# A change to a kernel

A Trainium2 kernel in raw Bass. Each change is traced through the code before it is run; then its result is given, and at the end why.

## The inputs

From the reference program:

~~~python
kernel_name = 'mk_early_fusion_d2_tok_img768_r4_1d703c'
~~~

The reference program's inputs, by name, type and shape:

~~~text
x: float32 [32, 3, 128, 128]
txt: float32 [32, 32, 192]
L0_tok_weight: float32 [192, 3, 16, 16]
L0_tok_move_bias: float32 [3]
L0_attn_Wq: float32 [192, 192]
L0_attn_bq: float32 [192]
L0_attn_Wk: float32 [192, 192]
L0_attn_bk: float32 [192]
L0_attn_Wv: float32 [192, 192]
L0_attn_bv: float32 [192]
L0_attn_Wo: float32 [192, 192]
L0_attn_bo: float32 [192]
L0_ffn_slots: float32 [64, 192]
L0_ffn_scale: float32 [64]
L0_ffn_fc1_weight: float32 [64, 192, 768]
L0_ffn_fc1_bias: float32 [64, 768]
L0_ffn_fc2_weight: float32 [64, 768, 192]
L0_ffn_fc2_bias: float32 [64, 192]
L0_ffn_norm_weight: float32 [192]
L1_attn_Wq: float32 [192, 192]
L1_attn_Wk: float32 [192, 192]
L1_attn_Wv: float32 [192, 192]
L1_ffn_Wr: float32 [192, 8]
L1_ffn_W1: float32 [8, 192, 768]
L1_ffn_b1: float32 [8, 768]
L1_ffn_W2: float32 [8, 768, 192]
L1_ffn_b2: float32 [8, 192]
~~~

## The kernel

This version passes the check below. Parts that the changes do not touch are left out, as marked.

~~~python
from contextlib import ExitStack
import itertools
import math
import numpy as np
import concourse.bass as bass
from concourse import mybir
F32 = mybir.dt.float32
BF16 = mybir.dt.bfloat16
F32R = mybir.dt.float32r
ALU = mybir.AluOpType
ACT = mybir.ActivationFunctionType
AX = mybir.AxisListType
B = 32
T_IMG, T_TXT = 64, 32
T = T_IMG + T_TXT
D = 192
HALF = D // 2
PATCH, CIN = 16, 3
KP = CIN * PATCH * PATCH
KC = KP // 128
NH, DH = 12, 16
HH = NH // 2
HPAD = 32
# ... lines 24 to 26 left out
def slot_rows():
    rows = np.arange(NS)
# ... lines 29 to 33 left out
NS = 64
F = 768
FC = F // 128
GS = 8
NGR = NS // GS
SC = 4
SH = NS // 2
KQ = D // 64
UNIT = 2 * KQ * F
NU = 7
PER = 4
NE = 8
NW1, NW2K = NE * F, NE * D
NW2 = FC * NW2K
# ... lines 48 to 58 stand in the diff
    eng.wait_ge(sem, b * per + per)
def reused(eng, sem, b, depth, per=1):
    if not isinstance(b, int) or b >= depth:
        eng.wait_ge(sem, b * per - (depth - 1) * per)
def steps(eng, n, stages, unroll=UNROLL, depth=UNROLL):
    last = max(lag for _, lag in stages)
    first = -(-(last + depth) // unroll) * unroll
    for t in range(first):
        for stage, lag in stages:
# ... lines 68 to 75 left out
        for stage, lag in stages:
# ... lines 77 to 80 left out
        for stage, lag in stages:
# ... lines 82 to 95 left out
def build(nc, A):
    with ExitStack() as ctx:
        g = Prog(nc)
        def sem(name):
            return ctx.enter_context(nc.semaphore(name))
        def sb(name, shape, dt=F32):
            return ctx.enter_context(nc.sbuf_tensor(name, shape, dt))
# ... lines 103 to 109 stand in the diff
        g.nmr = sb("nmr", [T, B])
        g.lnt = sb("lnt", [T, 4, B])
        g.late = sb("late", [128, 6 * D + 4 * D + T + 2 * NE])
        g.a1 = dict(zip(("wqkv", "cos", "sin", "nsin", "mask", "wr"),
                        carve(g.late, ([HALF, 2, 3 * D], [T, 2 * D], [T, D], [T, D], [T, T], [HALF, 2, NE]))))
        g.s_a1, g.s_means = sem("s_a1"), sem("s_means")
        NF = NU - 2
        assert NW + NW2K == NF * UNIT and 4 * NW2K == B * D
        held = ExitStack()
        g.flat = held.enter_context(nc.sbuf_tensor("flat", [128, NF * UNIT + B * D], F32))
        g.ring = [g.flat[:, u * UNIT:(u + 1) * UNIT] for u in range(NF)]
        g.h = g.flat[0:T, NF * UNIT:].rearrange("p (b d) -> p b d", d=D)
# ... lines 122 to 127 stand in the diff
        with ExitStack() as lists:
            def small(name, shape):
                return lists.enter_context(nc.sbuf_tensor(name, shape, F32))
            with ExitStack() as layer0:
                def small0(name, shape):
                    return layer0.enter_context(nc.sbuf_tensor(name, shape, F32))
# ... lines 134 to 137 left out
                with ExitStack() as weights:
                    def weight(name, shape):
                        return weights.enter_context(nc.sbuf_tensor("a_" + name, shape, F32))
# ... lines 141 to 150 left out
                soft_moe(nc, A, g)
            g.clear_sems()
            held.close()
            expert_weights(nc, g, held)
            g.lg = small("t_lg", [T, B, NE])
            g.colsum = small("t_colsum", [T, NE])
            g.iota, g.padrow = small("iota", [128, 128]), small("padrow", [128, 2])
            g.before, g.tokid = small("before", [T, T]), small("tokid", [T, B])
            g.s_rw = g.phase_sem("s_rw")
            attention1(nc, A, g)
            route(nc, A, g)
        expert_tiles(nc, A, g)
        held.close()
def carve(whole, shapes):
    at = 0
    for rows, *rest in shapes:
        size = math.prod(rest)
        part = whole[0:rows, at:at + size]
        yield part if len(rest) == 1 else part.rearrange("p (a b) -> p a b", a=rest[0]) if len(rest) == 2 else (
            part.rearrange("p (a b c) -> p a b c", a=rest[0], b=rest[1]))
        at += size
def layernorm_scale(eng_v, eng_s, g, s):
    st = g.stats
    mean, half_diff, var, sq = (g.lnt[:, i, :] for i in range(4))
    if eng_v is not None:
        v = eng_v
        v.tensor_tensor(mean, st[:, :, 1], st[:, :, 4], ALU.add).then_inc(s, 1)
        v.tensor_tensor(half_diff, st[:, :, 1], st[:, :, 4], ALU.subtract).then_inc(s, 1)
# ... lines 179 to 192 left out
def expert_weights(nc, g, held):
    def halves(name, shape):
        return held.enter_context(nc.sbuf_tensor("w_" + name, shape, F32R))
    names = ("a", "b", *range(FC))
    size = {n: NW1 if n in ("a", "b") else NW2K for n in names}
# ... lines 198 to 214 stand in the diff
        if gr + 1 < NGR:
            pairs.append((gr + 1, 0))
        pairs.append((gr, 2))
    return [(gr, part + i) for gr, part in pairs for i in range(2)]
ORDER = use_order()
TURN = {unit: u for u, unit in enumerate(ORDER)}
def load_unit(sp, A, g, u):
    gr, part = ORDER[u]
# ... lines 223 to 231 left out
def load_attention0(sp, A, g):
    w = g.a0
    sp.dma_start(w["sl"][:, :], A["slots"]).then_inc(g.s_slw, 16)
    sp.dma_start(w["sl_scale"][:, :], A["slot_scale"].unsqueeze(1)).then_inc(g.s_slw, 16)
    sp.dma_start(g.nw[:, :], A["norm_w"].unsqueeze(0).broadcast_to([T, D])).then_inc(g.s_slw, 16)
# ... lines 237 to 243 left out
def attention0(nc, A, g):
    CH = 4
    NQ = B // CH
    NU_ROWS = 12
    LAG = 5
    LAST = B + LAG + 5
    NTOKI = B * T_IMG
    CHT = 512
    NCH = NTOKI // CHT
    TPC = CHT // 128
    SPC = CHT // T_IMG
    with ExitStack() as ctx:
        def sem(name):
            return g.phase_sem("a_" + name)
        def sb(name, shape, dt=F32):
            return ctx.enter_context(nc.sbuf_tensor("a_" + name, shape, dt))
# ... lines 260 to 264 left out
        last = g.ring[NU - 2]
# ... lines 266 to 294 left out
        s_x = [sem(f"x{c}") for c in range(NCH)]
# ... lines 296 to 300 left out
        s_xn, s_bo, s_xTp, s_xTs, s_qp, s_kp, s_vp, s_qs, s_ks, s_vs = (
            sem(n) for n in ("xn", "bo", "xTp", "xTs", "qp", "kp", "vp", "qs", "ks", "vs"))
        s_sc, s_mx, s_sub, s_exp, s_sum = (sem(n) for n in ("sc", "mx", "sub", "exp", "sum"))
# ... lines 304 to 332 left out
        def wide(small, n):
            return small.unsqueeze(2).broadcast_to([small.shape[0], small.shape[1], n])
# ... lines 335 to 394 left out
            def add_bias(b):
                pool.wait_ge(s_xn, b + 1)
                pool.tensor_tensor(g.h[:, b, :], g.h[:, b, :], bo[:, :], ALU.add).then_inc(s_bo, 1)
# ... lines 398 to 490 left out
                def stage(b):
                    act.wait_ge(s_pTp, b * NG + r + 1)
                    if b >= 1:
                        act.wait_ge(s_oTp, b)
                    act.activation(pT[:, r, :, :], bank_pT(b, r).rearrange("p (h t) -> p h t", t=T), ACT.Copy).then_inc(s_pTs, 1)
# ... lines 496 to 768 left out
            def turn(r):
                def stage(b):
                    if r == 0:
                        pe.wait_ge(s_exp, b + 1)
                    if b == B - 1:
                        pe.wait_ge(s_pTs, b * NG)
                    elif b or r:
                        pe.wait_ge(s_pTs, b * NG + r)
                    for j in range(HG):
                        mm = pe.transpose(bank_pT(b, r)[:, j * T:(j + 1) * T], p[:, b % 2, r * HG + j, :], g.ident[0:T, 0:T])
                    mm.then_inc(s_pTp, 1)
                return stage
# ... lines 781 to 895 left out
        def sb(name, shape, dt=F32):
            return ctx.enter_context(nc.sbuf_tensor("m_" + name, shape, dt))
# ... lines 898 to 900 left out
def slot_ffn(nc, A, g):
    with ExitStack() as ctx:
        def sem(name):
            return g.phase_sem("f_" + name)
        def sb(name, shape, dt=F32):
            return ctx.enter_context(nc.sbuf_tensor("f_" + name, shape, dt))
        NCK = 2 * FC
        N2 = F // 2
        hid = sb("hid", [128, 2, F])
# ... lines 910 to 916 left out
        s_b1, s_b2, s_h1, s_hid_a, s_hid_v, s_hTp, s_hb, s_gelu, s_y2p, s_y2s = (
            sem(n) for n in ("b1", "b2", "h1", "hid_a", "hid_v", "hTp", "hb", "gelu", "y2p", "y2s"))
        b_h = [[g.ps[:, 2 * n + r, 0:N2] for r in range(2)] for n in range(2)]
        b_hT = [g.ps[:, 4 + q, :] for q in range(3)]
        b_y = g.ps[:, 7, 0:2 * D].rearrange("p (m d) -> p m d", m=4)
# ... lines 922 to 974 left out
            def add_bias(gr):
                for q in range(3):
                    v.wait_ge(s_hTp, 3 * gr + q + 1)
                    if gr >= 1:
                        v.wait_ge(s_y2p, 2 * gr)
                    v.tensor_tensor(hT[:, 4 * q:4 * q + 4, :].rearrange("p k (c b) -> p k c b", c=SC),
                                    b_hT[q].rearrange("p (k c b) -> p k c b", k=4, c=SC),
                                    b1[:, gr, 4 * q:4 * q + 4, :].unsqueeze(3).broadcast_to([128, 4, SC, B]),
                                    ALU.add).then_inc(s_hb, 1)
# ... lines 984 to 999 left out
        def _(pe):
# ... lines 1001 to 1004 left out
            def first(gr):
                w1 = [landed(gr, i).rearrange("p (c k f) -> p c k f", c=2, k=KQ) for i in range(2)]
                if gr >= 1:
                    pe.wait_ge(s_hid_a, 2 * gr)
                    pe.wait_ge(s_hid_v, 2 * gr)
                for n in range(2):
                    for k in range(KQ):
                        for c in range(SC):
                            for r in range(2):
                                rows = slice(64 * r, 64 * r + 64)
                                mm = pe.matmul(b_h[n][r][B * c:B * (c + 1), :], g.yT[rows, k, SC * gr + c, :],
                                               w1[c // 2][rows, c % 2, k, n * N2:(n + 1) * N2],
                                               start=(k == 0), stop=(k == KQ - 1), tile_position=(64 * r, B * c))
                    mm.then_inc(s_h1, 1)
            def turn(gr):
                pe.wait_ge(s_hid_a, 2 * gr + 2)
                pe.wait_ge(s_hid_v, 2 * gr + 2)
                for q in range(3):
                    if gr >= 1:
                        pe.wait_ge(s_hb, 3 * (gr - 1) + q + 1)
                    for m in range(4):
                        r, k = (4 * q + m) // FC, (4 * q + m) % FC
                        mm = pe.transpose(b_hT[q][:, 128 * m:128 * (m + 1)], hid[:, r, 128 * k:128 * (k + 1)], g.ident[:, :])
                    mm.then_inc(s_hTp, 1)
            def second(gr):
                for r in range(2):
                    w2 = landed(gr, 2 + r).rearrange("p (c k d) -> p c k d", c=SC, k=FC)
                    pe.wait_ge(s_gelu, 3 * gr + 2 + r)
                    if gr >= 1:
                        pe.wait_ge(s_y2s, gr)
                    for j in range(2):
                        for k in range(FC):
                            for quad in range(4):
                                c, half = 2 * j + quad % 2, quad // 2
                                mm = pe.matmul(b_y[32 * quad:32 * quad + 32, 2 * r + j, :],
                                               hT[:, FC * r + k, B * c:B * (c + 1)],
                                               w2[:, c, k, half * HALF:(half + 1) * HALF], start=(k == 0),
                                               stop=(k == FC - 1), tile_position=(0, 32 * quad))
                    mm.then_inc(s_y2p, 1)
# ... lines 1044 to 1051 left out
            for part, bank in enumerate(b_mean):
                at = 2 * D * part
# ... lines 1054 to 1056 left out
def attention1(nc, A, g):
    with ExitStack() as ctx:
        def sem(name):
            return g.phase_sem("b_" + name)
        def sb(name, shape, dt=F32):
            return ctx.enter_context(nc.sbuf_tensor("b_" + name, shape, dt))
# ... lines 1063 to 1074 left out
        s_keep, s_hTp, s_hTs, s_gp, s_gs, s_ones = (
            sem(n) for n in ("keep", "hTp", "hTs", "gp", "gs", "ones"))
        (s_xTp, s_xTs, s_qk, s_v, s_vs, s_ra, s_rot, s_rTp, s_rTs, s_sc, s_msk, s_mx, s_nm, s_exp, s_rs,
         s_pTp, s_pTs, s_o, s_res, s_st, s_ln) = (sem(n) for n in (
             "xTp", "xTs", "qk", "v", "vs", "ra", "rot", "rTp", "rTs", "sc", "msk", "mx", "nm", "exp", "rs",
             "pTp", "pTs", "o", "res", "st", "ln"))
        b_x = g.ps[0:HALF, 0, 0:2 * T].rearrange("p (k t) -> p k t", k=2)
# ... lines 1082 to 1087 left out
        b_hT = g.ps[0:HALF, 7, 0:2 * T].rearrange("p (k t) -> p k t", k=2)
# ... lines 1089 to 1093 left out
        PART = 8
        s_cmm, s_cres, s_cst, s_lnv, s_lnl, s_lnr, s_csp, s_css, s_wc = (
            sem(n) for n in ("cmm", "cres", "cst", "lnv", "lnl", "lnr", "csp", "css", "wc"))
        block = ctx.enter_context(nc.Block())
        @block.sync
        def _(sp):
            sp.wait_ge(s_cmm, B)
            sp.dma_start(g.iota[:, :], A["iota"]).then_inc(g.s_rw, 16)
            sp.dma_start(g.padrow[:, :], A["padrow"]).then_inc(g.s_rw, 16)
# ... lines 1103 to 1108 stand in the diff
                v.wait_ge(s_cmm, b + 1)
                two = g.h[:, b, :].rearrange("p (two d) -> p two d", two=2)
                v.tensor_tensor(two, g.ps[0:T, 2 * (b % NB):2 * (b % NB) + 2, 0:HALF], two, ALU.add).then_inc(s_cres, 1)
# ... lines 1112 to 1114 left out
            def variance(c):
                part = slice(c * PART, (c + 1) * PART)
# ... lines 1117 to 1119 left out
                v.tensor_tensor(half_diff, st[:, :, 1], st[:, :, 4], ALU.subtract).then_inc(s_lnv, 1)
# ... lines 1121 to 1126 left out
            def rotate(b, i):
# ... lines 1128 to 1132 left out
                scale = g.rstd[:, bass.ds(b, 1)]
# ... lines 1134 to 1174 left out
        def _(pool):
# ... lines 1176 to 1187 left out
            def split_low(b, i):
                n = b - SPLIT_AT
                if 0 <= n < len(g.pieces):
                    _, full, hi, lo = g.pieces[n]
# ... lines 1192 to 1251 left out
        def _(pe):
            for b in range(B):
                if b >= NB:
                    pe.wait_ge(s_cres, b - NB + 1)
                for half in range(2):
                    rows = slice(NS * half, NS * half + NS)
# ... lines 1258 to 1298 left out
            def turn_h(b, i):
# ... lines 1300 to 1304 left out
                mm.then_inc(s_hTp, 1)
# ... lines 1306 to 1320 left out
def route(nc, A, g):
    with ExitStack() as ctx:
        def sem(name):
            return g.phase_sem("r1_" + name)
        def sb(name, shape, dt=F32):
            return ctx.enter_context(nc.sbuf_tensor("r1_" + name, shape, dt))
        iota, padrow, before, tokid = g.iota, g.padrow, g.before, g.tokid
        ones = sb("ones", [T, 256])
        m = sb("m", [T, 2, B])
# ... lines 1330 to 1336 stand in the diff
        place = sb("place", [T, 2, B])
        tile = sb("tile", [T, 2, B])
        row = sb("row", [T, 2, B])
        NP = 8
        PART = NPAIR // NP
        b1s = sb("b1s", [128, NE * F // 128])
        b1_hi = sb("b1_hi", [128, NE * F // 128], F32R)
        b1_lo = sb("b1_lo", [128, NE * F // 128], F32R)
        s_b1, s_b1h, s_b1l = sem("b1"), sem("b1h"), sem("b1l")
        ohp = sb("ohp", [T, 2, PART, 128], F32R)
# ... lines 1347 to 1353 stand in the diff
        MAGIC = 1.5 * 2 ** 23
        b_intra = g.ps[0:T, 0, 0:256].rearrange("p (e b) -> p e b", e=NE)
        b_cnt = g.ps[0:T, 1, 0:256].rearrange("p (e b) -> p e b", e=NE)
        b_list = g.ps[:, 2, 0:4 * NTILES].rearrange("p (c n) -> p c n", c=4)
        block = ctx.enter_context(nc.Block())
        @block.sync
        def _(sp):
            sp.dma_start(A["out"][0:NTOK, :].rearrange("(b t) d -> t b d", t=T), g.h[:, :, :]).then_inc(s_h, 16)
            sp.dma_start(b1s[:, :], A["moe_b1"].rearrange("e (q f) -> (e q) f", f=NE * F // 128)).then_inc(s_b1, 16)
            sp.wait_ge(s_zero, 1)
            sp.dma_start(A["out"][NTOK:NTOK + 128, :], zero[:, 0:D]).then_inc(s_tab, 16)
            sp.dma_start(A["xtab"][NTOK:NTOK + 128, :], zero[:, :]).then_inc(s_tab, 16)
            rows = A["xtab"][0:NTOK, :].rearrange("(b t) d -> t b d", t=T)
            for q in range(4):
                sp.wait_ge(s_norm, (q + 1) * B // 4)
                part = slice(q * B // 4, (q + 1) * B // 4)
                sp.dma_start(rows[:, part, 0:D], g.h[:, part, :]).then_inc(s_tab, 16)
                sp.dma_start(rows[:, part, D:DX], g.h[:, part, 2 * 64:D]).then_inc(s_tab, 16)
            sp.wait_ge(s_tab, 10 * 16)
            sp.wait_ge(g.s_b1r, 32)
        @block.gpsimd
        def _(pool):
            pool.memset(ones[:, :], 1.0).then_inc(s_ones, 1)
            pool.memset(zero[:, :], 0.0).then_inc(s_zero, 1)
# ... lines 1378 to 1387 stand in the diff
                pool.wait_ge(s_occ, q + 1)
                occ = info[:, q % 2, :, 0, :].bitcast(F32)
                cols = slice(PART * (q % half), PART * (q % half) + PART)
                pool.tensor_tensor(info[:, q % 2, :, 1, :], occ, tokid[:, cols].unsqueeze(2).broadcast_to([T, PART, NTILES]),
                                   ALU.mult).then_inc(s_info, 1)
                pool.tensor_tensor(info[:, q % 2, :, 3, :], occ, c_lo[:, q // half, cols].bitcast(F32).unsqueeze(
                    2).broadcast_to([T, PART, NTILES]), ALU.mult).then_inc(s_info, 1)
        @block.scalar
        def _(act):
# ... lines 1397 to 1399 left out
            act.activation(b1_hi[:, :], b1s[:, :], ACT.Copy).then_inc(s_b1h, 1)
            act.wait_ge(s_h, 16)
            with act.Fori(0, B // UNROLL) as j:
                for i in range(UNROLL):
                    hb = g.h[:, bass.ds(j * UNROLL + i, 1), :]
                    act.activation(hb, hb, ACT.Identity, scale=g.rstd[:, bass.ds(j * UNROLL + i, 1)],
                                   bias=g.nmr[:, bass.ds(j * UNROLL + i, 1)]).then_inc(s_norm, 1)
            act.wait_ge(s_tab, 10 * 16)
            for _, full, hi, _ in g.late_pieces:
                act.activation(hi, full, ACT.Copy).then_inc(g.s_hi, 1)
        @block.vector
        def _(v):
            done = [0]
            def link(ins):
                done[0] += 1
                ins.then_inc(s_v, 1)
                v.wait_ge(s_v, done[0])
            def wide(x, n):
                return x.unsqueeze(2).broadcast_to([x.shape[0], x.shape[1], n])
# ... lines 1419 to 1434 left out
            v.tensor_tensor(ex[:, :], m[:, 1, :], m[:, 0, :], ALU.subtract).then_inc(s_d, 1)
# ... lines 1436 to 1444 left out
            upto_, n_, tiles, ctiles, shift = (e8[:, i, :] for i in range(5))
            start = e8[:, 5, :]
            link(v.tensor_copy(upto_, cum[:, :, B - 1]))
# ... lines 1448 to 1459 stand in the diff
            for k in range(2):
                link(v.tensor_tensor(key[:, :, :], pos[:, :, :].rearrange("p e b -> p b e"), oh[:, k, :, :], ALU.mult))
                link(v.tensor_reduce(place[:, k, :], key[:, :, :], AX.X, ALU.add))
# ... lines 1463 to 1469 left out
            v.tensor_tensor(c_lo[:, :, :], c[:, :, :], c_hi[:, :, :].bitcast(F32), ALU.subtract).then_inc(s_clo, 1)
            for q in range(NP):
                cols = slice(PART * q, PART * q + PART)
                if q >= 2:
                    v.wait_ge(s_part, q - 1)
                v.tensor_tensor(info[:, q % 2, :, 0, :], iota[0:T, 0:NTILES].unsqueeze(1).broadcast_to([T, PART, NTILES]),
                                wide(flat(tile)[:, cols], NTILES), ALU.is_equal).then_inc(s_occ, 1)
                v.tensor_tensor(ohp[:, q % 2, :, :], iota[0:T, :].unsqueeze(1).broadcast_to([T, PART, 128]),
                                wide(flat(row)[:, cols], 128), ALU.is_equal).then_inc(s_ohp, 1)
# ... lines 1479 to 1486 stand in the diff
            link(v.tensor_copy(lst[:, 0, :], b_list[:, 0, :]))
            link(v.scalar_tensor_tensor(lst[:, 1, :], lst[:, 0, :], padrow[:, 1:2], b_list[:, 1, :], ALU.mult, ALU.add))
            link(v.tensor_scalar(g.idx[:, :], lst[:, 1, :], padrow[:, 0:1], None, ALU.add))
            link(v.tensor_copy(g.cw[:, :], b_list[:, 2, :]))
            link(v.tensor_tensor(g.cw[:, :], b_list[:, 3, :], g.cw[:, :], ALU.add))
        @block.tensor
        def _(pe):
            pe.wait_ge(s_both, 1)
# ... lines 1495 to 1497 left out
            for q in range(NP):
                pe.wait_ge(s_ohp, 2 * q + 2)
                pe.wait_ge(s_info, 2 * q + 2)
                for j in range(PART):
                    mm = pe.matmul(b_list, ohp[:, q % 2, j, :], info[:, q % 2, j, :, :], start=(q == 0 and j == 0),
                                   stop=(q == NP - 1 and j == PART - 1))
                mm.then_inc(s_list if q == NP - 1 else s_part, 1)
def expert_tiles(nc, A, g):
    with ExitStack() as ctx:
        def sem(name):
# ... lines 1508 to 1548 stand in the diff
                if t == NX - 1:
                    for n in on_pool:
# ... lines 1551 to 1585 stand in the diff
                v.wait_ge(g.s_hi, n_early + n + 1)
                _, full, hi, lo = g.late_pieces[n]
                v.tensor_tensor(lo, full, hi.bitcast(F32), ALU.subtract).then_inc(s_lo_v, 1)
# ... lines 1589 to 1670 stand in the diff
    xs = np.zeros_like(x)
    xs[:, :, 1:, 1:] = x[:, :, :-1, :-1]
# ... lines 1673 to 1676 left out
    q = {
# ... lines 1678 to 1680 left out
        "tok_move": np.tile(a["L0_tok_move_bias"], KP // CIN).reshape(KC, 128).T,
# ... lines 1682 to 1689 left out
    rows = slot_rows()
# ... lines 1691 to 1703 left out
    q["causal"] = np.where(np.tril(np.ones((T, T), bool)), 0.0, -1e30).astype(np.float32)
    q["a1_wqkv"] = np.concatenate([a["L1_attn_Wq"], a["L1_attn_Wk"], a["L1_attn_Wv"]], 1)
    q.update({"moe_wr": a["L1_ffn_Wr"], "moe_b1": a["L1_ffn_b1"], "moe_b2": a["L1_ffn_b2"]})
    w1, w2 = a["L1_ffn_W1"].transpose(1, 0, 2).reshape(D, NW1), a["L1_ffn_W2"]
    q["moe_w"] = np.concatenate([w1[:128], np.concatenate([w1[128:], w1[128:]], 0),
                                 w2.reshape(NE, FC, 128, D).transpose(2, 1, 0, 3).reshape(128, NW2)], 1)
    q["iota"] = np.tile(np.arange(128, dtype=np.float32), (128, 1))
    pad = NTOK + np.arange(128, dtype=np.float32)
    q["padrow"] = np.stack([pad, -pad], 1)
    q["before"] = np.triu(np.ones((T, T), np.float32), 1)
    q["tokid"] = (np.arange(T)[:, None] + T * np.arange(B)[None, :]).astype(np.float32)
    wo = np.zeros((2, HG, 2, DH, D), np.float32)
    heads = a["L0_attn_Wo"].reshape(NH, DH, D)
    for r in range(NG):
        for s in range(HG):
            wo[r // 2, s, r % 2] = heads[head_at(r, s)]
    q["a0_wo"] = wo.reshape(2 * 128, D)
    return {k: np.ascontiguousarray(v) for k, v in q.items()}
def declare(nc, arrays):
    A = {k: nc.dram_tensor(f"in_{k}", v.shape, mybir.dt.from_np(v.dtype), kind="ExternalInput").ap()
# ... lines 1724 to 1729 stand in the diff
    from concourse.bass_utils import run_bass_kernel_spmd as run
    arrays = lay_out(inputs)
# ... lines 1732 to 1735 left out
~~~

## The check

Each version is built for the chip and then run in the instruction-level simulator with its race detector on. The run must end, and the outputs must be finite and agree with the reference within bounds. A version can fail by a data race, a semaphore race, a deadlock, NaN or inf, wrong values, a read of memory that it has not written, or a refusal by the build. The simulator fills memory that was never written with NaN and refuses most reads of bytes that still belong to an earlier tile. The race detector takes semaphore waits and drains, with what follows from them, as order. Queue order serves between TensorE's matmuls and transposes, except in the row-tile case below; on another engine it does not order a compute instruction's write after an earlier compute instruction's read, whatever the distance. It also counts as data races, when nothing orders them, two engines on one PSUM bank and 32-partition quadrant, reads included; two matmuls from different row tiles of one tiling mode into one bank and quadrant; and two Pool instructions in which different Q7 cores both read or both write the same 16 partitions, the cores being counted from each operand's start partition. A wait on an engine's compute instruction covers its earlier compute instructions. Most reads of SBUF or PSUM bytes last written under another tensor's name are refused, padding included.

## Change 1, to the kernel above

~~~diff
--- before.py
+++ after.py
@@ -48,11 +48,14 @@
 NW = 2 * NW1 + NW2
 PIECE = F
 DX = 4 * 64
-NTILES = 55
+MT = 256
+NWB = 4
+NTB = 31
+NTILES = 2 * NTB
 NTOK = B * T
 NX = 4
 NPAIR = 2 * B
-assert NTILES >= (2 * NTOK + NE * 127) // 128 and UNIT == SC * FC * D
+assert NTB >= (2 * NTOK + NE * (MT - 1)) // MT and UNIT == SC * FC * D
 EPS = 1e-5
 UNROLL = 4
 def item(eng, sem, b, per=1):
@@ -103,7 +106,7 @@
         g.ident = sb("ident", [128, 128])
         g.idx = sb("idx", [128, NTILES], mybir.dt.uint32)
         g.cw = sb("cw", [128, NTILES])
-        g.te = sb("te", [128, NTILES], mybir.dt.int32)
+        g.te = sb("te", [128, NTB], mybir.dt.int32)
         g.s_const = sem("s_const")
         g.stats = sb("stats", [T, B, 6])
         g.rstd = sb("rstd", [T, B])
@@ -122,6 +125,8 @@
         g.s_e, g.s_hi, g.s_lo, g.s_top, g.s_b1r = (sem(n) for n in ("s_e", "s_hi", "s_lo", "s_top", "s_b1r"))
         g.s_x = [sem(f"s_x{i}") for i in range(NX)]
         g.s_add = sem("s_add")
+        g.s_w1d = sem("s_w1d")
+        g.s_w1 = [sem(f"s_w1_{i}") for i in range(NWB)]
         g.s_ring = [sem(f"s_ring{i}") for i in range(NU)]
         psum = ctx.enter_context(nc.psum_tensor("psum", [128, 8, 512], F32))
         g.ps = psum
@@ -198,17 +203,17 @@
     full = {n: g.flat[:, at:at + size[n]] for n, at in zip(names, itertools.accumulate(size.values(), initial=0))}
     lo = {n: halves(f"lo_{n}", [128, size[n]])[:, :] for n in ("a", "b")}
     pairs = halves("pairs", [128, 2, FC, NW2K])
-    hi = {n: halves(f"hi_{n}", [128, size[n]])[:, :] for n in ("a", "b")}
+    last = halves("hi_ab", [128, 2 * NW1])
+    hi = {n: last[:, i * NW1:(i + 1) * NW1] for i, n in enumerate(("a", "b"))}
+    g.w1_buf = [last[:, i * 4 * F:(i + 1) * 4 * F].rearrange("p (m f) -> p m f", m=4) for i in range(NWB)]
     for k in range(FC):
         lo[k], hi[k] = pairs[:, 0, k, :], pairs[:, 1, k, :]
-    g.w_lo = {n: lo[n].rearrange("p (e f) -> p e f", e=NE) for n in ("a", "b")}
-    g.w_hi = {n: hi[n].rearrange("p (e f) -> p e f", e=NE) for n in ("a", "b")}
+    g.w1_parts = [part.rearrange("p (e f) -> p e f", e=NE) for part in (lo["a"], hi["a"], lo["b"], hi["b"])]
     g.w_pairs = pairs[:, :, :, :].rearrange("p two k (e d) -> p two k e d", e=NE)
     def pieces(some):
         return [(n == "b", *(w[n][:, c:c + PIECE] for w in (full, hi, lo))) for n in some for c in range(0, size[n], PIECE)]
     g.pieces = pieces(("b", "a", 0, FC - 1))
     g.late_pieces = pieces(range(1, FC - 1))
-    g.b1_rows = hi["b"][64:66, :]
 def use_order():
     pairs = [(0, 0)]
     for gr in range(NGR):
@@ -1103,6 +1108,16 @@
             sp.dma_start(g.before[:, :], A["before"]).then_inc(g.s_rw, 16)
             sp.dma_start(g.tokid[:, :], A["tokid"]).then_inc(g.s_rw, 16)
             sp.dma_start(g.flat[:, 0:NW], A["moe_w"]).then_inc(g.s_e, 16)
+            for first, (low, high) in ((2, (2, 3)), (0, (0, 1))):
+                done = NE if first else 2 * NE
+                sp.wait_ge(g.s_hi, done)
+                sp.wait_ge(g.s_lo, done)
+                if first:
+                    sp.wait_ge(g.s_top, NE)
+                for m in (low, high):
+                    for rows in ((slice(0, 64), slice(66, 128)) if m == 3 else (slice(0, 128),)):
+                        sp.dma_start(A["w1tab"][:, rows, m * F:(m + 1) * F].rearrange("e p f -> p e f"),
+                                     g.w1_parts[m][rows, :, :].bitcast(F32)).then_inc(g.s_w1d, 16)
         @block.vector
         def _(v):
             def add_slots(b):
@@ -1330,7 +1345,7 @@
         ex = sb("ex", [T, B])
         c = sb("c", [T, 2, B])
         key, oh, both, cnt, cum, zero, tef, lst = carve(g.late, (
-            [T, B, NE], [T, 2, B, NE], [T, B, NE], [T, NE, B], [T, NE, B], [128, DX], [T, NTILES], [128, 2, NTILES]))
+            [T, B, NE], [T, 2, B, NE], [T, B, NE], [T, NE, B], [T, NE, B], [128, DX], [T, NTB], [128, 2, NTILES]))
         lg2 = cum[:, :, :].rearrange("p e b -> p (e b)").rearrange("p (b e) -> p b e", e=NE)
         pos = cum
         e8 = sb("e8", [T, 6, NE])
@@ -1347,7 +1362,7 @@
         info = sb("info", [T, 2, PART, 4, NTILES], F32R)
         c_hi = sb("c_hi", [T, 2, B], F32R)
         c_lo = sb("c_lo", [T, 2, B], F32R)
-        tge = sb("tge", [T, NTILES, NE])
+        tge = key[:, 0:NTB, :]
         s_h, s_zero, s_norm, s_tab = (sem(n) for n in ("h", "zero", "norm", "tab"))
         s_ones, s_v, s_d, s_ex, s_both, s_pre, s_occ, s_info, s_ohp, s_part, s_chi, s_clo, s_list = (
             sem(n) for n in ("ones", "v", "d", "ex", "both", "pre", "occ", "info", "ohp", "part", "chi", "clo", "list"))
@@ -1378,10 +1393,9 @@
             pool.wait_ge(s_b1h, 1)
             pool.tensor_tensor(b1_lo[:, :], b1s[:, :], b1_hi[:, :].bitcast(F32), ALU.subtract).then_inc(s_b1l, 1)
             pool.wait_ge(s_b1l, 1)
-            pool.wait_ge(g.s_lo, len(g.pieces))
-            pool.wait_ge(g.s_top, sum(p[0] for p in g.pieces))
             for i, row in enumerate((b1_hi, b1_lo)):
-                pool.dma_start(g.b1_rows[i:i + 1, :].rearrange("a (p f) -> a p f", p=128), row[:, :]).then_inc(g.s_b1r, 16)
+                pool.dma_start(A["w1tab"][:, 64 + i, 3 * F:4 * F].rearrange("e (q f) -> e q f", q=16),
+                               row[:, :].bitcast(F32)).then_inc(g.s_b1r, 16)
             pool.wait_ge(s_clo, 1)
             half = NP // 2
             for q in range(NP):
@@ -1448,12 +1462,12 @@
             link(v.memset(start, 0.0))
             link(v.tensor_copy(e8[:, 5, 1:NE], e8[:, 0, 0:NE - 1]))
             link(v.tensor_tensor(n_, upto_, start, ALU.subtract))
-            link(v.tensor_scalar(tiles, n_, 1.0 / 128, 127.0 / 128 - 0.5 + 1.0 / 256, ALU.mult, ALU.add))
+            link(v.tensor_scalar(tiles, n_, 1.0 / MT, (MT - 1.0) / MT - 0.5 + 0.5 / MT, ALU.mult, ALU.add))
             link(v.tensor_scalar(tiles, tiles, MAGIC, None, ALU.add))
             link(v.tensor_scalar(tiles, tiles, -MAGIC, None, ALU.add))
             link(v.tensor_tensor_scan(ctiles, ones[:, 0:NE], tiles, 0.0, ALU.mult, ALU.add))
             link(v.tensor_tensor(shift, ctiles, tiles, ALU.subtract))
-            link(v.scalar_tensor_tensor(shift, shift, 128.0, start, ALU.mult, ALU.subtract))
+            link(v.scalar_tensor_tensor(shift, shift, float(MT), start, ALU.mult, ALU.subtract))
             link(v.tensor_tensor(pos[:, :, :], cum[:, :, :], cnt[:, :, :], ALU.subtract))
             link(v.tensor_tensor(pos[:, :, :], b_intra, pos[:, :, :], ALU.add))
             link(v.tensor_tensor(pos[:, :, :], pos[:, :, :], wide(shift, B), ALU.add))
@@ -1479,8 +1493,8 @@
                 v.wait_ge(s_occ, q + 1)
                 v.tensor_tensor(info[:, q % 2, :, 2, :], info[:, q % 2, :, 0, :].bitcast(F32),
                                 wide(flat(c_hi)[:, cols].bitcast(F32), NTILES), ALU.mult).then_inc(s_ohp, 1)
-            link(v.tensor_tensor(tge[:, :, :], wide(iota[0:T, 0:NTILES], NE),
-                                 ctiles.unsqueeze(1).broadcast_to([T, NTILES, NE]), ALU.is_ge))
+            link(v.tensor_tensor(tge[:, :, :], wide(iota[0:T, 0:NTB], NE),
+                                 ctiles.unsqueeze(1).broadcast_to([T, NTB, NE]), ALU.is_ge))
             link(v.tensor_reduce(tef[:, :], tge[:, :, :], AX.X, ALU.add))
             link(v.tensor_scalar(g.te[0:T, :], tef[:, :], float(NE - 1), None, ALU.min))
             v.wait_ge(s_list, 1)
@@ -1508,41 +1522,50 @@
             return g.phase_sem("x_" + name)
         def sb(name, shape, dt=F32):
             return ctx.enter_context(nc.sbuf_tensor("x_" + name, shape, dt))
-        N2 = F // 2
-        xg = sb("xg", [128, NX, DX])
-        one = sb("one", [128, 128])
-        x_hi = sb("x_hi", [128, 2, 128], F32R)
-        x_lo = sb("x_lo", [128, 2, 128], F32R)
-        hid = sb("hid", [128, F])
-        h_hi = sb("h_hi", [128, FC, 128], F32R)
-        h_lo = sb("h_lo", [128, FC, 128], F32R)
+        NF1 = 3
+        NYS = 4
+        BEHIND = 10
+        xg, ys = carve(g.late, ([128, NX, DX], [128, NYS, D]))
+        one = sb("one", [128, 256])
+        x_hi = sb("x_hi", [128, 2, 2, MT], F32R)
+        x_lo = sb("x_lo", [128, 2, 2, MT], F32R)
+        h_hi = sb("h_hi", [128, FC, MT], F32R)
+        h_lo = sb("h_lo", [128, FC, MT], F32R)
         b2 = sb("b2", [128, NE, D])
-        ys = sb("ys", [128, 2, D])
-        (s_b2, s_mem, s_one, s_lo_v, s_sum, s_xTp, s_xh, s_xl, s_h1, s_r0, s_r1, s_hTp, s_hh, s_hl, s_y, s_ya, s_ys) = (
-            sem(n) for n in ("b2", "mem", "one", "lo_v", "sum", "xTp", "xh", "xl", "h1", "r0", "r1", "hTp", "hh", "hl", "y", "ya",
-                             "ys"))
+        (s_b2, s_mem, s_one, s_lo_v, s_sum, s_xTp, s_xh, s_xl, s_h1, s_hh, s_hl, s_y, s_ya, s_ys) = (
+            sem(n) for n in ("b2", "mem", "one", "lo_v", "sum", "xTp", "xh", "xl", "h1", "hh", "hl", "y", "ya", "ys"))
         s_x, s_add = g.s_x, g.s_add
-        b_x = g.ps[:, 0, 0:256].rearrange("p (k t) -> p k t", k=2)
-        b_h = [g.ps[:, 1 + n, 0:N2] for n in range(2)]
-        b_hT = [g.ps[:, 3 + n, 0:3 * 128].rearrange("p (k t) -> p k t", k=3) for n in range(2)]
-        b_y = [g.ps[:, 5 + i, 0:2 * D].rearrange("p (two d) -> p two d", two=2) for i in range(2)]
+        b_x = g.ps[:, 0, 0:2 * MT].rearrange("p (k t) -> p k t", k=2)
+        b_f = [g.ps[:, 1 + n, 0:MT] for n in range(NF1)]
+        b_y = [[g.ps[:, 4 + 2 * i + half, 0:2 * D].rearrange("p (two d) -> p two d", two=2) for half in range(2)]
+               for i in range(2)]
         n_early = len(g.pieces)
         on_pool = [n for n in range(len(g.late_pieces)) if n % 2 == 1]
         on_vector = [n for n in range(len(g.late_pieces)) if n % 2 == 0]
         block = ctx.enter_context(nc.Block())
         @block.sync
         def _(sp):
-            sp.dma_start(b2[:, :, :], A["moe_b2"].unsqueeze(0).broadcast_to([128, NE, D])).then_inc(s_b2, 16)
+            sp.wait_ge(g.s_w1d, 5 * 16)
+            sp.wait_ge(g.s_b1r, 32)
+            for i in range(NTB):
+                e = sp.value_load(g.te[0:1, i:i + 1], min_val=0, max_val=NE - 1)
+                if i >= NWB:
+                    sp.wait_ge(s_h1, (i - NWB + 1) * FC)
+                sp.dma_start(g.w1_buf[i % NWB].bitcast(F32), A["w1tab"][bass.ds(e, 1), :, :].rearrange("a p (m f) -> p (a m) f", m=4)
+                             ).then_inc(g.s_w1[i % NWB], 16)
+                if i == 0:
+                    sp.dma_start(b2[:, :, :], A["moe_b2"].unsqueeze(0).broadcast_to([128, NE, D])).then_inc(s_b2, 16)
         @block.gpsimd
         def _(pool):
             pool.memset(one[:, :], 1.0).then_inc(s_mem, 1)
             pool.wait_ge(s_mem, 1)
-            pool.tensor_copy(x_lo[64:128, 1, :], one[64:128, :]).then_inc(s_one, 1)
-            pool.wait_ge(s_one, 1)
-            for t in range(NTILES + 4):
+            for n in range(2):
+                pool.tensor_copy(x_lo[64:128, n, 1, :], one[64:128, :]).then_inc(s_one, 1)
+                pool.wait_ge(s_one, n + 1)
+            for t in range(NTILES + BEHIND):
                 if t < NTILES:
                     if t >= NX:
-                        pool.wait_ge(s_xTp, t - NX + 1)
+                        pool.wait_ge(s_xTp, (t - NX) // 2 + 1)
                     pool.indirect_dma_start(out=xg[:, t % NX, :], out_offset=None, in_=A["xtab"][:, :],
                                             in_offset=bass.IndirectOffsetOnAxis(ap=g.idx[:, t:t + 1], axis=0)
                                             ).then_inc(s_x[t % NX], 16)
@@ -1551,35 +1574,36 @@
                         pool.wait_ge(g.s_hi, n_early + n + 1)
                         _, full, hi, lo = g.late_pieces[n]
                         pool.tensor_tensor(lo, full, hi.bitcast(F32), ALU.subtract).then_inc(g.s_lo, 1)
-                i = t - 4
+                i = t - BEHIND
                 if i >= 0:
                     pool.wait_ge(s_ys, i + 1)
-                    if i >= 1:
-                        pool.wait_ge(s_add, 16 * i)
+                    if i >= 2:
+                        pool.wait_ge(s_add, 32 * (i // 2))
                     pool.indirect_dma_start(out=A["out"][:, :],
                                             out_offset=bass.IndirectOffsetOnAxis(ap=g.idx[:, i:i + 1], axis=0),
-                                            in_=ys[:, i % 2, :], in_offset=None, compute_op=ALU.add).then_inc(s_add, 16)
+                                            in_=ys[:, i % NYS, :], in_offset=None, compute_op=ALU.add).then_inc(s_add, 16)
             pool.wait_ge(s_add, 16 * NTILES)
         @block.scalar
         def _(act):
             def x_copy(i, u):
                 item(act, s_xTp, i)
-                reused(act, s_h1, i, 1, 2)
-                act.activation(x_hi[:, :, :], b_x, ACT.Copy).then_inc(s_xh, 1)
-            def relu(i, u):
-                reused(act, s_hTp, i, 1, 2)
-                act.wait_ge(s_h1, i * 2 + 1)
-                act.activation(hid[:, 0:N2], b_h[0], ACT.Relu).then_inc(s_r0, 1)
-            def turn_copy(i, u):
-                reused(act, s_y, i, 1)
-                for n in range(2):
-                    act.wait_ge(s_hTp, i * 2 + n + 1)
-                    act.activation(h_hi[:, 3 * n:3 * n + 3, :], b_hT[n], ACT.Copy).then_inc(s_hh, 1)
-            def weigh(i, u):
-                item(act, s_ya, i)
-                act.activation(ys[:, u % 2, :], ys[:, u % 2, :], ACT.Copy,
-                               scale=g.cw[:, bass.ds(i, 1)]).then_inc(s_ys, 1)
-            steps(act, NTILES, [(relu, 1), (x_copy, 0), (turn_copy, 1), (weigh, 2)])
+                reused(act, s_h1, i, 2, FC)
+                act.activation(x_hi[:, u % 2, :, :], b_x, ACT.Copy).then_inc(s_xh, 1)
+            def relu(k):
+                def stage(i, u):
+                    act.wait_ge(s_h1, i * FC + k + 1)
+                    if not isinstance(i, int) or i >= 1:
+                        act.wait_ge(s_y, i * FC + (k + 1 - FC))
+                    act.activation(h_hi[:, k, :], b_f[k % NF1], ACT.Relu).then_inc(s_hh, 1)
+                return stage
+            def weigh(half):
+                def stage(i, u):
+                    act.wait_ge(s_ya, i * 2 + half + 1)
+                    out = ys[:, (2 * u + half) % NYS, :]
+                    act.activation(out, out, ACT.Copy, scale=g.cw[:, bass.ds(i * 2 + half, 1)]).then_inc(s_ys, 1)
+                return stage
+            steps(act, NTB, [(relu(0), 1), (relu(1), 1), (x_copy, 0), (weigh(0), 3), (relu(2), 1), (weigh(1), 3),
+                             (relu(3), 1), (relu(4), 1), (relu(5), 1)])
         @block.vector
         def _(v):
             for n in on_vector:
@@ -1589,82 +1613,89 @@
             v.wait_ge(s_b2, 16)
             def x_rest(i, u):
                 item(v, s_xh, i)
-                v.tensor_tensor(x_lo[:, 0, :], b_x[:, 0, :], x_hi[:, 0, :].bitcast(F32), ALU.subtract)
-                v.tensor_tensor(x_lo[0:64, 1, :], b_x[0:64, 1, :], x_hi[0:64, 1, :].bitcast(F32),
+                v.tensor_tensor(x_lo[:, u % 2, 0, :], b_x[:, 0, :], x_hi[:, u % 2, 0, :].bitcast(F32), ALU.subtract)
+                v.tensor_tensor(x_lo[0:64, u % 2, 1, :], b_x[0:64, 1, :], x_hi[0:64, u % 2, 1, :].bitcast(F32),
                                 ALU.subtract).then_inc(s_xl, 1)
-            def relu(i, u):
-                reused(v, s_hTp, i, 1, 2)
-                v.wait_ge(s_h1, i * 2 + 2)
-                v.tensor_scalar(hid[:, N2:F], b_h[1], 0.0, None, ALU.max).then_inc(s_r1, 1)
-            def turn_rest(i, u):
-                for n in range(2):
-                    v.wait_ge(s_hh, i * 2 + n + 1)
-                    v.tensor_tensor(h_lo[:, 3 * n:3 * n + 3, :], b_hT[n], h_hi[:, 3 * n:3 * n + 3, :].bitcast(F32),
-                                    ALU.subtract).then_inc(s_hl, 1)
-            def add_bias(i, u):
-                e = v.value_load(g.te[0:1, bass.ds(i, 1)], min_val=0, max_val=NE - 1)
-                item(v, s_y, i)
-                if not isinstance(i, int) or i >= 2:
-                    v.wait_ge(s_add, i * 16 - 16)
-                v.tensor_tensor(ys[:, u % 2, :].unsqueeze(1), b_y[u % 2][:, 0, :].unsqueeze(1), b2[:, bass.ds(e, 1), :],
-                                ALU.add).then_inc(s_sum, 1)
-                item(v, s_sum, i)
-                v.tensor_tensor(ys[:, u % 2, :], b_y[u % 2][:, 1, :], ys[:, u % 2, :], ALU.add).then_inc(s_ya, 1)
-            steps(v, NTILES, [(relu, 1), (x_rest, 0), (turn_rest, 1), (add_bias, 2)])
+            def relu_rest(k):
+                def stage(i, u):
+                    v.wait_ge(s_hh, i * FC + k + 1)
+                    v.scalar_tensor_tensor(h_lo[:, k, :], b_f[k % NF1], 0.0, h_hi[:, k, :].bitcast(F32),
+                                           ALU.max, ALU.subtract).then_inc(s_hl, 1)
+                return stage
+            def add_bias(half):
+                def stage(i, u):
+                    e = v.value_load(g.te[0:1, bass.ds(i, 1)], min_val=0, max_val=NE - 1)
+                    item(v, s_y, i, FC)
+                    if not isinstance(i, int) or i >= 2:
+                        v.wait_ge(s_add, i * 32 + (16 * (half + 1) - 16 * NYS))
+                    out, bank = ys[:, (2 * u + half) % NYS, :], b_y[u % 2][half]
+                    v.tensor_tensor(out.unsqueeze(1), bank[:, 0, :].unsqueeze(1), b2[:, bass.ds(e, 1), :],
+                                    ALU.add).then_inc(s_sum, 1)
+                    v.wait_ge(s_sum, i * 2 + half + 1)
+                    v.tensor_tensor(out, bank[:, 1, :], out, ALU.add).then_inc(s_ya, 1)
+                return stage
+            steps(v, NTB, [(add_bias(0), 3), (relu_rest(0), 1), (relu_rest(1), 1), (x_rest, 0), (add_bias(1), 3),
+                           (relu_rest(2), 1), (relu_rest(3), 1), (relu_rest(4), 1), (relu_rest(5), 1)])
         @block.tensor
         def _(pe):
-            pe.wait_ge(s_one, 1)
-            pe.wait_ge(g.s_lo, n_early)
-            pe.wait_ge(g.s_b1r, 32)
+            pe.wait_ge(s_one, 2)
             regs = [pe.alloc_register(f"tile_expert{u}") for u in range(UNROLL)]
             def pick(i, u):
                 pe.reg_load(regs[u], g.te[0:1, bass.ds(i, 1)])
             def expert(u):
                 return pe.snap(regs[u], min_val=0, max_val=NE - 1)
-            def weights(w, rows, e, cols):
-                return w[0:rows, bass.ds(e, 1), cols].rearrange("p a f -> p (a f)")
             def transpose_x(i, u):
-                if isinstance(i, int):
-                    pe.wait_ge(s_x[u], 16 * (i // NX + 1))
-                else:
-                    pe.wait_ge(s_x[u], (i - u) * (16 // NX) + 16)
+                at = 2 * (u % 2)
+                for half in range(2):
+                    if isinstance(i, int):
+                        pe.wait_ge(s_x[at + half], 16 * (i // 2 + 1))
+                    else:
+                        pe.wait_ge(s_x[at + half], (i - u) * 8 + (16 * (u // 2) + 16))
                 reused(pe, s_xl, i, 1)
                 for k in range(2):
-                    mm = pe.transpose(b_x[:, k, :], xg[:, u, k * 128:(k + 1) * 128], g.ident[:, :])
+                    for half in range(2):
+                        mm = pe.transpose(b_x[:, k, 128 * half:128 * half + 128], xg[:, at + half, k * 128:(k + 1) * 128],
+                                          g.ident[:, :])
                 mm.then_inc(s_xTp, 1)
-            def first(i, u):
-                e = expert(u)
-                item(pe, s_xl, i)
-                terms = ((x_hi, 0, g.w_lo["a"], 128), (x_hi, 0, g.w_hi["a"], 128), (x_lo, 0, g.w_hi["a"], 128),
-                         (x_hi, 1, g.w_lo["b"], 128), (x_lo, 1, g.w_hi["b"], 66))
-                for n in range(2):
-                    for m, (x, k, w, rows) in enumerate(terms):
-                        mm = pe.matmul(b_h[n], x[0:rows, k, :], weights(w, rows, e, slice(n * N2, (n + 1) * N2)),
+            def first(k):
+                def stage(i, u):
+                    w = g.w1_buf[u % NWB]
+                    cols = slice(128 * k, 128 * k + 128)
+                    if k == 0:
+                        item(pe, s_xl, i)
+                        if isinstance(i, int):
+                            pe.wait_ge(g.s_w1[i % NWB], 16 * (i // NWB + 1))
+                        else:
+                            pe.wait_ge(g.s_w1[u % NWB], (i - u) * (16 // NWB) + 16)
+                    if not isinstance(i, int) or i * FC + k >= NF1:
+                        pe.wait_ge(s_hl, i * FC + (k + 1 - NF1))
+                    terms = ((x_hi, 0, 0, 128), (x_hi, 0, 1, 128), (x_lo, 0, 1, 128), (x_hi, 1, 2, 128), (x_lo, 1, 3, 66))
+                    for m, (x, c, part, rows) in enumerate(terms):
+                        mm = pe.matmul(b_f[k % NF1], w[0:rows, part, cols], x[0:rows, u % 2, c, :],
                                        start=(m == 0), stop=(m == len(terms) - 1))
                     mm.then_inc(s_h1, 1)
-            def turn(i, u):
-                item(pe, s_r0, i)
-                item(pe, s_r1, i)
-                reused(pe, s_hl, i, 1, 2)
-                for n in range(2):
-                    for k in range(3):
-                        c = 3 * n + k
-                        mm = pe.transpose(b_hT[n][:, k, :], hid[:, c * 128:(c + 1) * 128], g.ident[:, :])
-                    mm.then_inc(s_hTp, 1)
-            def second(i, u):
-                if isinstance(i, int) and i == 0:
-                    pe.wait_ge(g.s_lo, n_early + len(on_pool))
-                    pe.wait_ge(s_lo_v, len(on_vector))
-                e = expert(u)
-                reused(pe, s_ya, i, 2)
-                for k in range(FC):
-                    pe.wait_ge(s_hl, i * 2 + k // 3 + 1)
-                    pe.matmul(b_y[u % 2], h_hi[:, k, :], g.w_pairs[:, :, k, bass.ds(e, 1), :].rearrange("p two a d -> p two (a d)"),
-                              start=(k == 0), stop=False)
-                    mm = pe.matmul(b_y[u % 2][:, 1, :], h_lo[:, k, :], g.w_pairs[:, 1, k, bass.ds(e, 1), :].rearrange(
-                        "p a d -> p (a d)"), start=False, stop=(k == FC - 1))
-                mm.then_inc(s_y, 1)
-            steps(pe, NTILES, [(pick, 0), (transpose_x, 0), (second, 2), (turn, 1), (first, 0)])
+                return stage
+            def second(k):
+                def stage(i, u):
+                    if isinstance(i, int) and i == 0 and k == 0:
+                        pe.wait_ge(g.s_lo, n_early + len(on_pool))
+                        pe.wait_ge(s_lo_v, len(on_vector))
+                    e = expert(u)
+                    if k == 0:
+                        reused(pe, s_ya, i, 2, 2)
+                    pe.wait_ge(s_hl, i * FC + k + 1)
+                    for half in range(2):
+                        part, bank = slice(128 * half, 128 * half + 128), b_y[u % 2][half]
+                        pe.matmul(bank, h_hi[:, k, part],
+                                  g.w_pairs[:, :, k, bass.ds(e, 1), :].rearrange("p two a d -> p two (a d)"),
+                                  start=(k == 0), stop=False)
+                        mm = pe.matmul(bank[:, 1, :], h_lo[:, k, part], g.w_pairs[:, 1, k, bass.ds(e, 1), :].rearrange(
+                            "p a d -> p (a d)"), start=False, stop=(k == FC - 1))
+                    mm.then_inc(s_y, 1)
+                return stage
+            steps(pe, NTB, [(pick, 0), (first(0), 1), (second(0), 2), (first(1), 1), (second(1), 2), (transpose_x, 0),
+                            (first(2), 1), (second(2), 2), (first(3), 1), (second(3), 2), (first(4), 1), (second(4), 2),
+                            (first(5), 1), (second(5), 2)])
 def lay_out(i):
     a = {k: np.asarray(v) for k, v in i.items()}
     x = a["x"]
@@ -1724,6 +1755,7 @@
          for k, v in arrays.items()}
     A["out"] = nc.dram_tensor("out_h", (NTOK + 128, D), F32, kind="ExternalOutput").ap()
     A["xtab"] = nc.dram_tensor("xtab", (NTOK + 128, DX), F32, kind="Internal").ap()
+    A["w1tab"] = nc.dram_tensor("w1tab", (NE, 128, 4 * F), F32, kind="Internal").ap()
     return A
 def kernel(**inputs):
     import concourse.bacc as bacc
~~~

### Trace

1. The diff, hunk by hunk.
- Constants: `MT = 256`, `NWB = 4`, `NTB = 31`, `NTILES = 62`.
- `g.te` becomes `[128, NTB]`; new semaphores `g.s_w1d` and `g.s_w1[4]`.
- `expert_weights`: `hi_ab` is one tensor, cut into hi a and hi b and also into four `g.w1_buf`; `g.w1_parts` is new.
- `attention1` sync: five DMAs store the W1 parts to DRAM `w1tab`.
- `route`: `tge` aliases `key`; the bias rows go to `w1tab`; tile counts use `MT`.
- `expert_tiles`: blocks of 256 tokens, W1 loaded per block, `xg` and `ys` carved from `g.late`, PSUM banks re-cut, the waits on `s_add` and the PE, ACT and DVE stages rewritten.
- `declare`: `w1tab` `(8, 128, 3072)`.

2. Tile count. (2*3072 + 8*255)//256 = 8184//256 = 31, so the assert holds. `b_list` takes 4*62 = 248 fp32 of one bank's 512. The rounding term is 255/256 - 0.5 + 1/512: n = 256 gives 1 + 0.498, which rounds to 1; n = 257 gives 1.502, which rounds to 2. The ceiling is right.

3. `g.late` has 1152 + 768 + 96 + 16 = 2032 columns. `route` carves 256 + 512 + 4*256 + 31 + 124 = 1947, and `expert_tiles` carves 1024 + 768 = 1792. Both fit. `key[:, 0:NTB, :]` takes 31 of 32 rows, and `key`'s earlier writes and reads in the printed loop are chained by `link`.

4. Is `w1tab` wholly written before it is read? m = 2, 0 and 1 store 128 rows each; m = 3 stores rows 0-63 and 66-127; Pool stores rows 64 and 65. That is five `s_w1d` increments and two `s_b1r`. The loader waits `g.s_w1d, 5 * 16` and `g.s_b1r, 32`, the full totals. The bias partition is e*16 + q with 48 columns, which matches `"e (q f) -> e q f", q=16`. Closed.

5. Can `w1_buf` overwrite hi a or hi b while they are read? The stores follow `s_hi`, `s_lo` and, for b, `s_top >= NE`, with eight pieces of 768 per half. The increments of the early pieces stand in left-out lines. The loads come after `s_w1d` has reached 80, and the writes stay within the name `hi_ab`. Reuse: load 4 waits `s_h1 >= 6`, the end of block 0's `first`. PE waits on `s_w1[i % 4]`, one semaphore per buffer; at i = 4 that is 32. Closed.

6. A DMA writes `w1_buf` through `.bitcast(F32)`, and a matmul reads it as F32R. The bitcast avoids a cast on the sync queue. The Trainium skill does not say that a producer's dtype is refused here, so this stays a small doubt.

7. PSUM. `b_x` fills bank 0, `b_f` banks 1-3, `b_y` banks 4-7. For `b_f[k % 3]`, ACT reads after `s_h1`, DVE after `s_hh`, and PE rewrites after `s_hl >= 6i + k - 2`, the item three back. For `b_x`, DVE follows `s_xh`, and PE follows `s_xl >= i`. For `b_y`, PE at i = 2 waits `s_ya >= 2`, both halves of block 0. No two engines share a bank unordered.

8. SBUF reuse. `x_hi` at i = 2 waits `s_h1 >= 6`. `h_hi[k]` at i waits `s_y >= 6(i-1) + k + 1`. `h_lo[k]` follows `s_hh`, so it inherits that. For `xg`, gather t = 4 waits `s_xTp >= 1`; PE at i = 2 waits 32 on slots 0 and 1. All agree.

9. Deadlock? DVE at block j needs scatters up to tile 2j-3, which Pool issues after gather 2j+7. That gather needs `s_xTp >= j + 2`, blocks 0 to j+1. `add_bias` of j runs at step j+3, after PE has transposed those. No cycle appears.

10. Scatters. Previously, scatter i waited `16 * i`, so one was in flight at a time. Now the wait is `pool.wait_ge(s_add, 32 * (i // 2))` for i >= 2. Scatters 0 and 1 have no `s_add` wait; 2 and 3 both wait 32; 60 and 61 both wait 960. Each pair may be in flight together, and both add 16 to the one semaphore `s_add`.

11. Who waits on a value between the two? DVE `add_bias(half)` waits `i * 32 + (16 * (half + 1) - 16 * NYS)`. For half 1 this is 32i - 32: 32 at i = 2, a full pair. For half 0 it is 32i - 48: 16 at i = 2, 48 at i = 3, 912 at i = 30. At i = 2 it protects `ys` slot 0, which scatter 0 reads. Scatter 1 waits only for `s_ys >= 2`, so its increments can supply the 16 before scatter 0 has ended.

12. Does an order close this? Both run on Pool's software queue. The Trainium skill's DMA page says that the engines of a DMA finish independently and that two DMAs in flight on one semaphore can fill each other's count. It asks for one semaphore per in-flight slot. `s_x` and `s_w1` follow that; `s_add` does not. DVE's other waits (`s_y`, its own `s_sum`) follow nothing that scatter 0 has completed. This is a wait that different increments can meet, in every middle trip.

13. Is there also a clash in `out`? A pair belongs to one expert, so its real tokens differ. A pad entry in partition p is row `NTOK + p` in both tiles. A last block with under 128 tokens makes both halves add into the same pad rows with no wait between them. That is an unordered read-modify-write in DRAM.

14. Remaining: the sync engine loads `te` 31 times, with indices below `NTB`. `x_lo` rows 64-127 of both buffers are set by two copies, and PE waits `s_one >= 2`. `one` is [128, 256], which matches `MT`. The SBUF total cannot be formed; `expert_tiles` grows by about 4 KiB.

15. Ranking. The half-0 wait on `s_add` is ambiguous at its first use, block 2, whatever the data. The pad-row clash, or a detector that sees two overlapping adds into `out`, is the second candidate and would be a data race. The F32R bitcast is a lesser doubt. The version is expected to fail by a semaphore race on `s_add`.

Verdict before the run: it fails with a semaphore race (chance of passing: 14 in 100).

### Result

The version failed with a semaphore race.

~~~text
SemaphoreRace: DVE (I-15571) waits for semaphore $112 s_add >= 16, which can be met by Pool (I-10686) (incremented it to 16) and also by Pool (I-10686) (incremented it to 16), Pool (I-10694) (incremented it to 32), Pool (I-10712) (incremented it to 64): on hardware the wait may pass after either.
~~~

## Trying a fix

Steps 10 to 12 found it: DVE's `s_add >= 16` is half 0 of block 2, and the Pool increments to 16 and 32 are scatters 0 and 1, unordered. One scatter at a time orders every increment and also removes step 13's pad-row clash, which a semaphore per half would leave.

~~~diff
--- before.py
+++ after.py
@@ -1578,6 +1578,6 @@
                 if i >= 0:
                     pool.wait_ge(s_ys, i + 1)
-                    if i >= 2:
-                        pool.wait_ge(s_add, 32 * (i // 2))
+                    if i >= 1:
+                        pool.wait_ge(s_add, 16 * i)
                     pool.indirect_dma_start(out=A["out"][:, :],
                                             out_offset=bass.IndirectOffsetOnAxis(ap=g.idx[:, i:i + 1], axis=0),
~~~

Scatter i now starts only after 16 * i, so DVE's 32i - 48 and 32i - 32 count exactly the scatters through tiles 2i - 4 and 2i - 3. Later increments follow the counted ones, and adds into `out` no longer overlap. No memory or semaphore is added, and Pool waits only for a scatter already issued, so no cycle arises. What remains is a fault hidden behind this one, such as the F32R buffer, the left-out lines or the space total. Chance of passing: 85 in 100.

The patched version passed the check.

The run confirms that the patched version passes; it was not run on a chip. The patch cures the race by putting back the `s_add` wait of the replaced kernel. It gives up the overlap of the two scatters of a pair, more order than the semaphore race needs; another place to mend is DVE's half-0 wait, raised to the pair's full count, which would leave the pad-row clash of step 13.

## Why change 1 failed

The deciding rule stands in the Trainium skill's DMA page: two DMAs in flight on one semaphore can fill each other's count. The replaced kernel's `16 * i` kept one scatter in flight, so DVE's `i * 16 - 16` was unambiguous.

On a chip (not run), DVE could overwrite slot 0 while scatter 0 still reads it, and wrong rows would be added to `out`. The page reports stale data from such sharing on trn2.

The trace in hindsight. Steps 10 to 12 decided it, and their arithmetic holds. Step 5 rested on left-out lines for the early pieces' increments. Step 6's `.bitcast(F32)` doubt is settled for the check, since the patched version keeps those lines and passes; so are the SBUF sum in step 14 and, with the stricter Pool wait, the deadlock question in step 9. Step 13's second candidate, both halves adding into the same pad rows, was not reported by this message. Whether it would have failed alone was not run.

To carry over. When a change lets two DMAs on one semaphore be in flight where one was before, check every wait on it: a threshold inside a pair can be met by the wrong DMA, while one at the pair's full count cannot if the next pair starts only after that count is reached, or only after the wait itself.
